# A change to a kernel

A Trainium2 kernel in raw Bass. Each change is traced through the code before it is run; then its result is given, and at the end why.

## The inputs

From the reference program:

~~~python
kernel_name = 'mk_conv_attn_hybrid_d2_conv_nhwc256_r4_ff904c'
~~~

The reference program's inputs, by name, type and shape:

~~~text
x: float32 [2, 16, 16, 64]
L0_conv_in_proj_w: float32 [64, 256]
L0_conv_conv_w: float32 [128, 128, 3, 3]
L0_conv_conv_b: float32 [128]
L0_conv_xproj_w: float32 [192, 128]
L0_conv_dt_w: float32 [4, 128, 16]
L0_conv_dt_b: float32 [4, 128]
L0_conv_A_logs: float32 [4, 128, 16]
L0_conv_Ds: float32 [4, 128]
L0_conv_out_proj_w: float32 [128, 64]
L1_attn_Wq: float32 [64, 64]
L1_attn_bq: float32 [64]
L1_attn_Wk: float32 [64, 64]
L1_attn_bk: float32 [64]
L1_attn_Wv: float32 [64, 64]
L1_attn_bv: float32 [64]
L1_ffn_router_w: float32 [8, 64]
L1_ffn_w1: float32 [8, 682, 64]
L1_ffn_w2: float32 [8, 64, 682]
L1_ffn_w3: float32 [8, 682, 64]
~~~

## The kernel

This version passes the check below. Parts that the changes do not touch are left out, as marked.

~~~python
import concourse.bass as bass
from concourse import mybir
from contextlib import ExitStack
FP32 = mybir.dt.float32
BF16 = mybir.dt.bfloat16
ALU = mybir.AluOpType
ACT = mybir.ActivationFunctionType
AX = mybir.AxisListType
B, H, W, C = 2, 16, 16, 64
L = H * W
T = B * L
P = 128
NT = T // P
D = 2 * C
N = 16
R = 16
K = 4
G = 32
E = 8
HID = 682
BODY = 4
LAG = 4
PAIRS = E // 2
STEPS = -(-2 * HID // P)
SHARED = HID // P
CUT = HID - SHARED * P
GROUPS = SHARED + 1
ORDER = [t for j in range(SHARED) for t in (j, SHARED + 1 + j)] + [SHARED]
TAPS = 9
# ... lines 30 to 42 stand in the diff
WIN = P + 4
NEG = -1.0e30
def hybrid_kernel(nc, x_grp, x_chan, x_tok, in_proj, conv_w, conv_b, xproj, dt_wb, a_logs, d_skip,
                  out_proj, w_qkv, w_router, w_up, w_down, out):
    ctx = ExitStack()
    with ctx:
        def sb(name, shape, dt=FP32):
            return ctx.enter_context(nc.sbuf_tensor(name, shape, dt))
        def sem(name):
            return ctx.enter_context(nc.semaphore(name))
        ps = ctx.enter_context(nc.psum_tensor("ps", [P, 8, 512], FP32))
        xg = sb("xg", [B * G, 2 * L])
        xc = sb("xc", [C, T])
        xt = sb("xt", [P, NT, C])
        w_in = sb("w_in", [C, 2 * D])
        w_conv = sb("w_conv", [D, TAPS, D])
        b_conv = sb("b_conv", [D, 1])
        w_xp = sb("w_xp", [D, K // 2, 2 * R + 4 * N])
        w_rep = sb("w_rep", [D, K, 3 * 2 * N])
        w_dt = sb("w_dt", [2 * R, K, D])
        w_xpT = sb("w_xpT", [2 * R, K // 2, D])
        w_comb = sb("w_comb", [D, K, D])
        b_dt = sb("b_dt", [D, K])
        a_log = sb("a_log", [D, K * N])
        a_exp = sb("a_exp", [D, K * N])
        a_neg = sb("a_neg", [D, K * N])
        dsk = sb("dsk", [D, K])
        w_out = sb("w_out", [D, C])
        wqkv = sb("wqkv", [C + 1, 3, C])
        w_rt = sb("w_rt", [C, E])
        wup = sb("wup", [2 * C, PAIRS, 2, HID])
        wdn = sb("wdn", [P, PAIRS, STEPS + 1, C])
        ident = sb("ident", [P, P])
        flip = sb("flip", [D, D])
# ... lines 77 to 79 left out
        rank = sb("rank", [P, E])
        st_g = sb("st_g", [B * G, 6])
        mr_g = sb("mr_g", [B * G, 2])
        sd_g = sb("sd_g", [B * G, 1])
        mr_c = sb("mr_c", [C, B, 2])
# ... lines 85 to 91 stand in the diff
        left = sb("left", [2 * 2 * N, T])
        delta = sb("delta", [D, K, T])
        du = sb("du", [D, 2, T])
        rings = sb("rings", [D, 4, BODY * T])
        da = rings[:, 0].rearrange("p (q b l) -> p q b l", q=BODY, b=B)
        hs, cs, hc = (rings[:, r].rearrange("p (q t) -> p q t", q=BODY) for r in (1, 2, 3))
        gated = rings[:].rearrange("p r (q t) -> p (r q) t", q=BODY)
        b_tok = sb("b_tok", [P, NT, 2, 2 * N])
        du_tok = sb("du_tok", [P, 2, NT, D])
        scaled = sb("scaled", [P, 2, NT, D])
        cb = sb("cb", [2 * N, T])
        cr = sb("cr", [D, ROWS, T])
        c_rows = nc.dram_tensor("c_rows", (K, N, T), FP32, kind="Internal").ap()
        yg = sb("yg", [D, T])
# ... lines 106 to 114 left out
        tnT = sb("tnT", [C + 1, T])
        wqkT = sb("wqkT", [C, 2, C + 1])
        w_qk = sb("w_qk", [C + 1, C + 1])
        qk = sb("qk", [C + 1, T])
# ... lines 119 to 124 left out
        fd = sb("fd", [P, T])
# ... lines 126 to 138 left out
        si = sb("si", [P, 2, T])
        ysb = sb("ysb", [P, T])
# ... lines 141 to 143 left out
        warm = sb("warm", [P, T], BF16)
        x_in, xc_in, xt_in, win_in, conv_in, prm_in, qkv_in, out_in = (
            sem(n) for n in ("x_in", "xc_in", "xt_in", "win_in", "conv_in", "prm_in", "qkv_in", "out_in"))
        up_in = [sem(f"up_in{i}") for i in range(PAIRS)]
        down_in = [sem(f"down_in{i}") for i in range(PAIRS)]
        stored = sem("stored")
        pool_step = sem("pool_step")
        dve_step = sem("dve_step")
        warm_set = sem("warm_set")
        dt_zero = sem("dt_zero")
        shared_zero = sem("shared_zero")
        pad_zero = sem("pad_zero")
        xp_in, dt_in = sem("xp_in"), sem("dt_in")
        xpT_ready, xpT_kept, comb_ready, comb_kept = (
            sem(n) for n in ("xpT_ready", "xpT_kept", "comb_ready", "comb_kept"))
        left_ready, last_weighted = sem("left_ready"), sem("last_weighted")
# ... lines 160 to 170 stand in the diff
            sem(n) for n in ("b_ready", "b_used", "c_ready", "c_kept", "da_ready", "scanned",
                             "weighted", "summed"))
        bt_ready, bt_kept, dut_ready, dut_kept, scaled_ready = (
            sem(n) for n in ("bt_ready", "bt_kept", "dut_ready", "dut_kept", "scaled_ready"))
        rows_kept, rows_out = sem("rows_kept"), sem("rows_out")
        row_in = [sem(f"row_in{i}") for i in range(ROWS)]
        y_ready, yg_ready, op_ready = (sem(n) for n in ("y_ready", "yg_ready", "op_ready"))
        var_ready, sdt_ready, tn_ready, tnT_ready, tnT_kept = (
            sem(n) for n in ("var_ready", "sdt_ready", "tn_ready", "tnT_ready", "tnT_kept"))
        wqkT_ready, wqkT_kept, wqk_ready, wqk_kept, tnT_kept_a = (
            sem(n) for n in ("wqkT_ready", "wqkT_kept", "wqk_ready", "wqk_kept", "tnT_kept_a"))
        qk_ready, v_ready, qk_kept_d, qk_kept_a, v_ones, v_kept, s_ready, mx_ready, pr_ready = (
            sem(n) for n in ("qk_ready", "v_ready", "qk_kept_d", "qk_kept_a", "v_ones", "v_kept", "s_ready",
                             "mx_ready", "pr_ready"))
        prT_ready, prT_kept_a, prT_kept_d, o_ready, fd_kept_d, fd_kept_a = (
            sem(n) for n in ("prT_ready", "prT_kept_a", "prT_kept_d", "o_ready", "fd_kept_d", "fd_kept_a"))
        fT_ready, lo_ready, lsub_ready, le_ready = (
            sem(n) for n in ("fT_ready", "lo_ready", "lsub_ready", "le_ready"))
        y_piece, y_turned, half_ready = (sem(n) for n in ("y_piece", "y_turned", "half_ready"))
        acc_set = sem("acc_set")
        up_ready, silu_ready, glu_ready, down_done, y_kept, yT_ready, y_added = (
            sem(n) for n in ("up_ready", "silu_ready", "glu_ready", "down_done", "y_kept", "yT_ready",
                             "y_added"))
# ... lines 194 to 204 stand in the diff
        def wait(eng, s, value):
            if isinstance(value, int) and value <= 0:
                return
            eng.wait_ge(s, value)
        def states_loop(body):
            for k in range(K):
# ... lines 211 to 217 stand in the diff
        PRM_IN = 16 * 4
        BANK_H, BANK_O = 0, 6
        @block.sync
        def _(sp):
            sp.dma_start(xg[:], x_grp).then_inc(x_in, 16)
            sp.dma_start(w_xp[:], xproj).then_inc(xp_in, 16)
            sp.dma_start(xc[:], x_chan).then_inc(xc_in, 16)
            sp.dma_start(w_in[:], in_proj).then_inc(win_in, 16)
            sp.dma_start(w_conv[:], conv_w).then_inc(conv_in, 16)
            sp.dma_start(b_conv[:], conv_b).then_inc(prm_in, 16)
            sp.dma_start(a_log[:], a_logs).then_inc(prm_in, 16)
            sp.dma_start(dsk[:], d_skip).then_inc(prm_in, 16)
            sp.dma_start(b_dt[:], dt_wb[R].rearrange("k d -> d k"), allow_slow_non_contiguous=True).then_inc(prm_in, 16)
            sp.dma_start(xt[:], x_tok).then_inc(xt_in, 16)
            sp.dma_start(w_out[:], out_proj).then_inc(out_in, 16)
            sp.dma_start(wqkv[:], w_qkv).then_inc(qkv_in, 16)
            sp.dma_start(w_rt[:], w_router).then_inc(qkv_in, 16)
            def load_up(pair):
                for which in range(2):
                    sp.dma_start(wup[which * C:(which + 1) * C, pair], w_up[:, pair, which]).then_inc(up_in[pair], 16)
            def load_down(pair):
                first, second, to = w_down[2 * pair], w_down[2 * pair + 1], wdn[:, pair]
                own = P - CUT
                full = (HID - own) // P
                last = HID - own - full * P
                for dst, src in (
                        (to[:, 0:SHARED, :], first[0:SHARED * P].rearrange("(j p) c -> p j c", p=P)),
                        (to[0:CUT, SHARED, :], first[SHARED * P:HID]),
                        (to[CUT:P, SHARED + 1, :], second[0:own]),
                        (to[:, SHARED + 2:SHARED + 2 + full, :],
                         second[own:own + full * P].rearrange("(j p) c -> p j c", p=P)),
# ... lines 249 to 265 stand in the diff
            sp.wait_ge(stored, 16 * B)
        @block.gpsimd
        def _(pool):
            done = [0]
            def step(ins):
                done[0] += 1
                ins.then_inc(pool_step, 1)
            def wait_steps():
                pool.wait_ge(pool_step, done[0])
            step(nc.gpsimd.memset(sel_grp[:], 0.0))
            step(nc.gpsimd.memset(ident[:], 0.0))
            step(nc.gpsimd.memset(sel_row[:], 0.0))
            step(nc.gpsimd.memset(flip[:], 0.0))
# ... lines 279 to 282 left out
            step(nc.gpsimd.affine_select(out=ident[:], in_=ident[:], compare_op=ALU.not_equal, fill=1.0,
                                         base=0, pattern=[[-1, P]], channel_multiplier=1))
            step(nc.gpsimd.affine_select(out=flip[:], in_=flip[:], compare_op=ALU.not_equal, fill=1.0,
                                         base=1 - D, pattern=[[1, D]], channel_multiplier=1))
# ... lines 287 to 297 left out
            for k in range(K):
                half, odd = k // 2, k % 2
                for col, row in [(0, 2 * R + N * odd), (N, 2 * R + 2 * N + N * odd)]:
                    for copy in range(3):
                        at = col + 2 * N * copy
                        step(nc.gpsimd.tensor_copy(w_rep[:, k, at:at + N], w_xp[:, half, row:row + N]))
# ... lines 304 to 306 left out
            for sign in (1, -1):
                wait_steps()
                step(nc.gpsimd.affine_select(out=band[:], in_=band[:], compare_op=ALU.is_ge, fill=NEG, base=REACH,
                                             pattern=[[sign * (L - WIN - P), 2], [sign, WIN]], channel_multiplier=-sign))
            step(nc.gpsimd.memset(pr[:], 0.0))
# ... lines 312 to 340 stand in the diff
            pool.wait_ge(part_kept, 2)
            nc.gpsimd.tensor_tensor(bc[2 * N:4 * N, 0, :], left[2 * N:4 * N], bc[2 * N:4 * N, 0, :], ALU.subtract).then_inc(part_kept, 1)
            pool.wait_ge(part_kept, 3)
            states_loop(body)
        @block.scalar
        def _(act):
            nc.scalar.preload_act_table_set("sqrt_and_others")
            act.wait_ge(dt_zero, 1)
            for odd in range(2):
                act.dma_start(w_dt[odd * R:(odd + 1) * R].rearrange("r (h o) d -> r h o d", o=2)[:, :, odd],
                              dt_wb[0:R].rearrange("r (h o) d -> r h o d", o=2)[:, :, odd]).then_inc(dt_in, 16)
            act.wait_ge(dve_step, 3)
            nc.scalar.activation(sd_g[:], mr_g[:, 1:2], ACT.Sqrt).then_inc(sd_ready, 1)
            act.wait_ge(xpT_ready, K // 2)
            nc.scalar.activation(w_xpT[:].rearrange("r h c -> r (h c)"), ps[0:2 * R, BANK_XPT, 0:K // 2 * D], ACT.Copy).then_inc(xpT_kept, 1)
# ... lines 356 to 358 left out
            for b in range(B):
                last = nc.scalar.activation(xpad[:, b, 1:H + 1, 1:W + 1],
                                            ps[:, 0, b * L:(b + 1) * L].rearrange("p (h w) -> p h w", h=H), ACT.Copy)
                last.then_inc(xi_padded, 1)
            act.wait_ge(xi_ready, 2)
# ... lines 364 to 403 stand in the diff
                    col = BODY * i + q
# ... lines 405 to 440 stand in the diff
                        nc.scalar.activation(wqkT[:].rearrange("d j c -> d (j c)"), ps[0:C, BANK_XP, 0:2 * (C + 1)],
                                             ACT.Copy).then_inc(wqkT_kept, 1)
                    elif n == QK_AT + 3:
# ... lines 444 to 450 stand in the diff
            act.wait_ge(var_ready, NT)
            nc.scalar.activation(sd[:], mv[:, :, 1], ACT.Sqrt, bias=eps[:]).then_inc(sdt_ready, 1)
            nc.scalar.preload_act_table_set("exp_and_others")
            act.wait_ge(tnT_ready, 2)
            nc.scalar.activation(tnT[0:C, L:T], ps[0:C, 3, 0:L], ACT.Copy).then_inc(tnT_kept_a, 1)
            act.wait_ge(qk_ready, 2)
            nc.scalar.activation(qk[:, L:T], ps[0:C + 1, 2, 0:L], ACT.Copy).then_inc(qk_kept_a, 1)
            for t in range(NT):
                act.wait_ge(mx_ready, t // 2 + 1)
                first = (t % 2) * (L - WIN)
                nc.scalar.activation(pr[:, t, first:first + WIN], ps[:, 5 + t // 2, (t % 2) * WIN:(t % 2 + 1) * WIN], ACT.Exp,
                                     bias=nm[:, t:t + 1]).then_inc(pr_ready, 1)
            act.wait_ge(prT_ready, NT)
            nc.scalar.activation(prT[:, NT - 1], ps[:, NT - 1, 0:2 * P], ACT.Copy).then_inc(prT_kept_a, 1)
            nc.scalar.preload_act_table_set("sqrt_and_others")
            act.wait_ge(var_ready, 2 * NT)
            nc.scalar.activation(sd[:], mv[:, :, 1], ACT.Sqrt, bias=eps[:]).then_inc(sdt_ready, 1)
            nc.scalar.preload_act_table_set("silu_and_others")
            act.wait_ge(fT_ready, 2)
            nc.scalar.activation(fd[:, L:T], ps[:, 7, 0:L], ACT.Copy).then_inc(fd_kept_a, 1)
            def keep_pair(pair):
                act.wait_ge(down_done, GROUPS * (pair + 1))
                wait(act, yT_ready, pair)
                nc.scalar.activation(ysb[:], ps[:, BANK_O + pair % 2, :], ACT.Copy).then_inc(y_kept, 1)
            for pair in range(PAIRS):
                for s in range(STEPS):
# ... lines 477 to 479 left out
                    wait(act, glu_ready, S - 1)
                    nc.scalar.activation(si[0:rows, S % 2, :], ps[0:rows, BANK_H + 2 * (S % 3), :],
                                         ACT.Silu).then_inc(silu_ready, 1)
                    if S == 7:
                        nc.scalar.preload_act_table_set("exp_and_others")
                        act.wait_ge(lsub_ready, 1)
                        nc.scalar.activation(le[:], lo[:], ACT.Exp).then_inc(le_ready, 1)
# ... lines 487 to 489 left out
            act.wait_ge(down_done, GROUPS * PAIRS)
            act.wait_ge(yT_ready, PAIRS - 1)
            for t in range(NT):
                nc.scalar.activation(ysb[:, t * P:(t + 1) * P], ps[:, BANK_O + (PAIRS - 1) % 2, t * P:(t + 1) * P],
                                     ACT.Copy).then_inc(y_piece, 1)
        @block.vector
        def _(dve):
# ... lines 497 to 514 left out
            for b in range(B):
                last = nc.vector.tensor_scalar(xn[:, b * L:(b + 1) * L], xc[:, b * L:(b + 1) * L], mr_c[:, b, 0:1],
                                               mr_c[:, b, 1:2], ALU.subtract, ALU.mult)
                last.then_inc(xn_ready, 1)
            nc.vector.memset(wdn[:, :, SHARED:SHARED + 2, :], 0.0).then_inc(shared_zero, 1)
            nc.vector.memset(da[:, :, :, 0:1], 0.0).then_inc(da_zero, 1)
# ... lines 521 to 527 stand in the diff
                chain(nc.vector.tensor_scalar(d_cross[:, half, :], ident[:], dsk[:, 2 * half:2 * half + 1], None, ALU.mult))
                nc.vector.scalar_tensor_tensor(d_cross[:, half, :], flip[:], dsk[:, 2 * half + 1:2 * half + 2],
                                               d_cross[:, half, :], ALU.mult, ALU.add).then_inc(diag_ready, 1)
            def step(ins):
                done[0] += 1
                ins.then_inc(dve_step, 1)
                return done[0]
            def body(k, i):
                if i == 0:
                    dve.wait_ge(du_ready, k + 1)
                def times_b(q):
                    n = k * N + BODY * i + q
                    if n in SCALED:
                        return
                    dve.wait_ge(b_ready, n + 1)
                    nc.vector.tensor_tensor(driven(q), driven(q), du[:, k % 2, :], ALU.mult).then_inc(b_used, 1)
                def scan(q):
                    n = k * N + BODY * i + q
                    dve.wait_ge(da_ready, n + 1)
                    if n in SCALED:
                        dve.wait_ge(b_ready, n + 1)
                    else:
                        dve.wait_ge(b_used, n + 1 - sum(m < n for m in SCALED))
# ... lines 551 to 563 stand in the diff
            nc.vector.tensor_tensor(left[:], ps[0:4 * N, BANK_XP, :], bc[0:4 * N, 0, :], ALU.subtract).then_inc(left_ready, 1)
            states_loop(body)
            dve.wait_ge(scanned, K * N)
            dve.wait_ge(row_in[row_slot(K * N - 1)], row_loads(K * N - 1))
            dve.wait_ge(summed, K * N - BODY)
            nc.vector.tensor_tensor(hc[:, BODY - 1], hs[:, BODY - 1], cr[:, row_slot(K * N - 1)], ALU.mult).then_inc(last_weighted, 1)
            dve.wait_ge(y_ready, 1)
            dve.wait_ge(z_done, 1)
            for b in range(B):
                one = slice(b * L, (b + 1) * L)
                nc.vector.tensor_tensor(yg[:, one], ps[:, BANK_Y, one], zs[:, one], ALU.mult).then_inc(yg_ready, 1)
# ... lines 575 to 579 left out
            def layer_norm(src, turn, last):
# ... lines 581 to 588 left out
                for b in range(B):
                    two = slice(2 * b, 2 * b + 2)
                    if turn == 1:
                        normed = nc.vector.tensor_tensor(tn[:, two], dm[:, two], rs[:, two].unsqueeze(2).broadcast_to([P, 2, C]),
                                                         ALU.mult)
                    else:
                        normed = nc.vector.tensor_tensor(
                            tn2[:, two], dm[:, two].unsqueeze(2).broadcast_to([P, 2, 2, C]),
                            rs[:, two].unsqueeze(2).unsqueeze(3).broadcast_to([P, 2, 2, C]), ALU.mult)
# ... lines 598 to 619 left out
            for b in range(B):
# ... lines 621 to 624 left out
                for t in (2 * b, 2 * b + 1):
                    normed = step(nc.vector.scalar_tensor_tensor(t2[:, t], o_b[:, t % 2, 0:C], rsum[:, t:t + 1], t1[:, t],
                                                                 ALU.mult, ALU.add))
# ... lines 628 to 641 left out
            def softmax():
# ... lines 643 to 645 left out
                chain(nc.vector.tensor_tensor(pb[:], le[:], over(g3[:], E), ALU.mult))
            def gate_step(S):
                if S == 8:
                    softmax()
                elif S == 9:
# ... lines 651 to 655 left out
                elif S == 11:
                    chain(nc.vector.tensor_tensor(oh1[:], key[:], over(g1[:], E), ALU.is_equal))
                    chain(nc.vector.scalar_tensor_tensor(pb2[:], oh1[:], -4.0, pb[:], ALU.mult, ALU.add))
                elif S == 12:
                    chain(nc.vector.tensor_reduce(m2[:], pb2[:], AX.X, ALU.max))
                    chain(nc.vector.tensor_tensor(key[:], pb2[:], over(m2[:], E), ALU.is_equal))
                elif S == 13:
                    chain(nc.vector.tensor_tensor(key[:], key[:], ranks, ALU.mult))
                    chain(nc.vector.tensor_reduce(g1[:], key[:], AX.X, ALU.max))
                elif S == 14:
                    chain(nc.vector.tensor_tensor(oh2[:], key[:], over(g1[:], E), ALU.is_equal))
                    chain(nc.vector.tensor_tensor(oh1[:], oh1[:], oh2[:], ALU.add))
                elif S == 15:
                    chain(nc.vector.tensor_tensor(g2[:], m1[:], m2[:], ALU.add))
                    chain(nc.vector.tensor_scalar(g2[:], g2[:], 1e-9, None, ALU.add))
                elif S == 16:
                    chain(nc.vector.reciprocal(g3[:], g2[:]))
                    chain(nc.vector.tensor_tensor(pb[:], pb[:], over(g3[:], E), ALU.mult))
                elif S == 17:
                    chain(nc.vector.tensor_tensor(gate[:], oh1[:], pb[:], ALU.mult))
            def add_pair(pair):
                dve.wait_ge(yT_ready, pair + 1)
                g_ap = gate[:, :, 2 * pair:2 * pair + 2].unsqueeze(3).broadcast_to([P, NT, 2, C])
                nc.vector.tensor_tensor(gy[:], ps[:, BANK_O + pair % 2, :].rearrange("p (t e c) -> p t e c", t=NT, e=2),
                                        g_ap, ALU.mult).then_inc(y_added, 1)
# ... lines 681 to 684 left out
            for pair in range(PAIRS):
                for s in range(STEPS):
# ... lines 687 to 691 left out
                    nc.vector.tensor_tensor(gated[0:rows, S % GATED, :], ps[0:rows, BANK_H + 2 * (S % 3) + 1, :],
                                            si[0:rows, S % 2, :], ALU.mult).then_inc(glu_ready, 1)
# ... lines 694 to 698 left out
                    if pair == PAIRS - 1 and s == 7:
                        chain(nc.vector.tensor_tensor(t1[:], acc[:, :, 0, :], acc[:, :, 1, :], ALU.add))
            def gate_last(t, e):
                at = 2 * (PAIRS - 1) + e
                return nc.vector.scalar_tensor_tensor((t2, res)[e][:, t], ps[:, t, e * C:(e + 1) * C], gate[:, t, at:at + 1],
                                                      (t1, t2)[e][:, t], ALU.mult, ALU.add)
# ... lines 705 to 713 left out
        def _(pe):
# ... lines 715 to 720 left out
            pe.wait_ge(pool_step, 7)
            for half in range(K // 2):
                nc.tensor.transpose(ps[0:2 * R, BANK_XPT, half * D:(half + 1) * D], w_xp[:, half, 0:2 * R], ident[:]).then_inc(xpT_ready, 1)
# ... lines 724 to 732 left out
            for half in range(K // 2):
                nc.tensor.matmul(ps[:, BANK_COMB, 2 * half * D:2 * (half + 1) * D], w_xpT[:, half, :],
                                 w_dt[:, 2 * half:2 * half + 2, :].rearrange("r k d -> r (k d)"), start=True,
# ... lines 736 to 738 left out
            for half in range(2):
                nc.tensor.matmul(ps[:, half, :], w_in[:, half * D:(half + 1) * D], xn[:], start=True,
                                 stop=True).then_inc(xi_ready, 1)
            pe.wait_ge(xi_padded, B)
            pe.wait_ge(conv_in, 16)
            for tap in range(TAPS):
                last = nc.tensor.matmul(ps[:, 2, :], w_conv[:, tap, :],
# ... lines 746 to 770 stand in the diff
                pe.wait_ge(scaled_ready, j + 1)
                for t in range(NT):
# ... lines 773 to 788 stand in the diff
                                 start=True, stop=True).then_inc(b_ready, 1)
            def body(k, i):
                if i == 0 and k:
                    pe.wait_ge(part_kept, 3 * (k + 1))
                for q in range(BODY):
                    n = k * N + BODY * i + q
                    if n >= BODY:
                        wait(pe, scanned, n - BODY + 1)
                        if n in SCALED:
# ... lines 798 to 805 stand in the diff
                                                    bc[:, k % 2, :], start=True, stop=True)
# ... lines 807 to 863 stand in the diff
                                        ident[0:C + 1, 0:C + 1]).then_inc(wqkT_ready, 1)
            def merge_qk():
# ... lines 866 to 878 stand in the diff
            project(0)
            pe.wait_ge(z_done, 1)
            for n in range(DIRECT):
                direct(BANKS_IN[n], n).then_inc(b_ready, 1)
                if n == 1:
                    for p in range(2):
                        last = direct(BANK_C + p, N + p)
                    last.then_inc(c_ready, 1)
            pe.wait_ge(part_kept, 3)
            pe.wait_ge(delta_ready, 1)
            spread_b(0, DIRECT)
            pe.wait_ge(diag_ready, K // 2)
            states_loop(body)
            for n in range(K * N - LAG, K * N):
# ... lines 893 to 901 left out
            for b in range(B):
                nc.tensor.matmul(ps[:, 5 + b, 0:2 * WIN], ident[:], band[:].rearrange("p t l -> p (t l)"), start=True,
                                 stop=True)
            keep_warm(8)
            for t in range(NT):
                pe.wait_ge(tn_ready, t // 2 + 1)
                last = nc.tensor.matmul(ps[0:C, 1 + 2 * (t // 2), (t % 2) * P:(t % 2 + 1) * P], tn[:, t, :], ident[:],
# ... lines 909 to 932 left out
            for t in range(NT):
                pe.wait_ge(pr_ready, t + 1)
                for kt in range(2):
                    last = nc.tensor.transpose(ps[:, t, kt * P:(kt + 1) * P], pr[:, t, kt * P:(kt + 1) * P], ident[:])
# ... lines 937 to 949 left out
            for t in range(NT):
                pe.wait_ge(tn_ready, B + t // 2 + 1)
                last = nc.tensor.transpose(ps[:, 6 + t // 2, (t % 2) * P:(t % 2 + 1) * P],
                                           tn2[:, t].rearrange("p a c -> p (a c)"), ident[:])
# ... lines 954 to 959 left out
            def ups(pair, s):
                S = STEPS * pair + s
                rows, at = tile_rows(s), ORDER[s] * P
                wait(pe, glu_ready, S - 2)
                for which in range(2):
                    weights = wup[which * C:(which + 1) * C, pair].rearrange("p e h -> p (e h)")
                    last = nc.tensor.matmul(ps[0:rows, BANK_H + 2 * (S % 3) + which, :], weights[:, at:at + rows],
                                            fd[which * C:(which + 1) * C, :], start=True, stop=True)
                last.then_inc(up_ready, 1)
            def downs(pair, j):
                pe.wait_ge(glu_ready, STEPS * pair + min(2 * j + 2, STEPS))
                if j == 0:
                    pe.wait_ge(down_in[pair], 16 * 5)
                    wait(pe, y_added, 2 * (pair - 2) + 1)
# ... lines 974 to 1005 left out
            for t in range(NT):
                pe.wait_ge(y_piece, t + 1)
                nc.tensor.transpose(ps[:, t, 0:P], ysb[:, t * P:(t + 1) * P], ident[:]).then_inc(y_turned, 1)
# ... lines 1009 to 1044 left out
~~~

## The check

Each version is built for the chip and then run in the instruction-level simulator with its race detector on. The run must end, and the outputs must be finite and agree with the reference within bounds. A version can fail by a data race, a semaphore race, a deadlock, NaN or inf, wrong values, a read of memory that it has not written, or a refusal by the build. The simulator fills memory that was never written with NaN and refuses most reads of bytes that still belong to an earlier tile.

## Change 1, to the kernel above

~~~diff
--- before.py
+++ after.py
@@ -30,13 +30,17 @@
 WARM_UP = 6
 GATED = 4 * BODY
 QK_AT = 3 * N
-DELTA_AT = [11, N + 2, 2 * N + 2]
-TIMES_AT = [13, N + 4, 2 * N + 4]
-BT_AT = 12
-DUT_AT = [N + 4, N + 14, 2 * N + 10]
-SCALED = [N + 8, N + 10, N + 12, N + 14, 2 * N + 6, 2 * N + 8, 2 * N + 10, 2 * N + 12, 2 * N + 14,
-          3 * N + 1, 3 * N + 3, 3 * N + 5, 3 * N + 7, 3 * N + 9, 3 * N + 11, 3 * N + 13]
+DELTA_AT = 11
+TIMES_AT = [13, N + 12, 2 * N + 12]
+PROJECT_AT = [5, N + 2, 2 * N + 2]
+TURN_AT = [1, N - 2, 2 * N - 2, 3 * N - 2]
+SCALED = [7, 9, 11, 15,
+          N + 1, N + 3, N + 7, N + 9, N + 11, N + 13, N + 15,
+          2 * N + 1, 2 * N + 3, 2 * N + 7, 2 * N + 9, 2 * N + 11, 2 * N + 13, 2 * N + 15,
+          3 * N + 1, 3 * N + 3, 3 * N + 5, 3 * N + 7, 3 * N + 8, 3 * N + 9, 3 * N + 11, 3 * N + 13, 3 * N + 15]
 SCALE_LEAD = 2
+ROWS_FROM = 4
+LOAD_AT = [N + 4, N + 14, 2 * N + 8, 3 * N + 2]
 DIRECT = 3
 ROWS = 6
 REACH = 3
@@ -85,7 +89,7 @@
         xn = sb("xn", [C, T])
         xpad = sb("xpad", [D, B, H + 2, W + 2])
         zs = sb("zs", [D, T])
-        u = sb("u", [D, K, T])
+        u = sb("u", [D, K // 2, T])
         d_cross = sb("d_cross", [D, K // 2, D])
         bc = sb("bc", [3 * 2 * N, 2, T], BF16)
         minus = sb("minus", [3 * 2 * N, 2 * 3 * 2 * N], BF16)
@@ -160,11 +164,11 @@
         da_zero = sem("da_zero")
         sd_ready, mr_ready, mrc_ready, mrc_copied, xn_ready = (
             sem(n) for n in ("sd_ready", "mr_ready", "mrc_ready", "mrc_copied", "xn_ready"))
-        flip_ready = sem("flip_ready")
         xi_ready, xi_padded, conv_ready, u_ready, turned_ready, z_done = (
             sem(n) for n in ("xi_ready", "xi_padded", "conv_ready", "u_ready", "turned_ready", "z_done"))
         proj_ready, rest_ready, part_kept = (
             sem(n) for n in ("proj_ready", "rest_ready", "part_kept"))
+        flip_ready, odd_kept = sem("flip_ready"), sem("odd_kept")
         aexp_ready, aneg_ready, diag_ready = (sem(n) for n in ("aexp_ready", "aneg_ready", "diag_ready"))
         dt_ready, delta_ready, du_ready = (sem(n) for n in ("dt_ready", "delta_ready", "du_ready"))
         b_ready, b_used, c_ready, c_kept, da_ready, scanned, weighted, summed = (
@@ -194,11 +198,13 @@
         def tile_rows(s):
             return min(P, 2 * HID - ORDER[s] * P)
         def row_slot(n):
-            return (n - N) % ROWS
+            return (n - ROWS_FROM) % ROWS
         def row_loads(n):
-            return 16 * ((n - N) // ROWS + 1)
+            return 16 * ((n - ROWS_FROM) // ROWS + 1)
         def groups_through(S):
             return GROUPS * (S // STEPS) + S % STEPS // 2 + 1
+        def of_odd(ap, odd):
+            return ap.rearrange("p (h o n) -> p h o n", h=K // 2, o=2)[:, :, odd, :]
         block = ctx.enter_context(nc.Block())
         def driven(q):
             return ps[:, BANKS_IN[q], :]
@@ -211,7 +217,8 @@
                 for i in range(N // BODY):
                     body(k, i)
         BANK_XP, BANK_C, BANK_Y = 2, 4, 6
-        BANK_DT = 7
+        BANKS_DT = (7, 4, 5, 2)
+        BANK_TURN = 4
         BANKS_IN = (0, 1, 3, 7)
         BANK_XPT, BANK_COMB = 3, 4
         BANK_WARM = 4
@@ -249,17 +256,17 @@
                         (to[0:last, SHARED + 2 + full, :], second[own + full * P:HID])):
                     sp.dma_start(dst, src).then_inc(down_in[pair], 16)
             sp.wait_ge(shared_zero, 1)
-            for pair in range(PAIRS):
-                load_up(pair)
-                load_down(pair)
-            for k in range(1, K):
-                sp.wait_ge(rows_kept, k)
+            for k in range(K):
+                sp.wait_ge(rows_kept, k + 1)
                 sp.dma_start(c_rows[k], cb[N:2 * N]).then_inc(rows_out, 16)
-                sp.wait_ge(rows_out, 16 * k)
-                for n in range(k * N, (k + 1) * N):
-                    if n >= N + ROWS:
+                sp.wait_ge(rows_out, 16 * (k + 1))
+                for n in range(max(k * N, ROWS_FROM), (k + 1) * N):
+                    if n >= ROWS_FROM + ROWS:
                         sp.wait_ge(weighted, n - ROWS + 1)
                     sp.dma_start(cr[:, row_slot(n)], c_rows[k, n % N:n % N + 1].broadcast_to([P, T])).then_inc(row_in[row_slot(n)], 16)
+                    if n in LOAD_AT:
+                        load_up(LOAD_AT.index(n))
+                        load_down(LOAD_AT.index(n))
             for b in range(B):
                 sp.wait_ge(half_ready, b + 1)
                 sp.dma_start(out[:, 2 * b:2 * b + 2, :], res[:, 2 * b:2 * b + 2, :]).then_inc(stored, 16)
@@ -312,29 +319,26 @@
             step(nc.gpsimd.memset(eps[:], 1e-5))
             def times_u(k):
                 pool.wait_ge(delta_ready, k + 1)
-                if k == 2:
-                    pool.wait_ge(turned_ready, 1)
-                else:
-                    pool.wait_ge(u_ready, (1, 2, 0, 3)[k])
-                nc.gpsimd.tensor_tensor(du[:, k % 2, :], delta[:, k, :], u[:, k, :], ALU.mult).then_inc(du_ready, 1)
+                pool.wait_ge(turned_ready, 1)
+                nc.gpsimd.tensor_tensor(du[:, k % 2, :], delta[:, k, :], u[:, k // 2, :], ALU.mult).then_inc(du_ready, 1)
             def body(k, i):
                 for q in range(BODY):
                     n = k * N + BODY * i + q
                     if n == K * N - 1:
                         break
                     wait(pool, scanned, n + 1)
-                    if k:
+                    if n >= ROWS_FROM:
                         pool.wait_ge(row_in[row_slot(n)], row_loads(n))
                     elif q % 2 == 0:
-                        pool.wait_ge(c_kept, BODY // 2 * i + q // 2 + 1)
+                        pool.wait_ge(c_kept, q // 2 + 1)
                     wait(pool, summed, n - BODY + 1)
-                    nc.gpsimd.tensor_tensor(hc[:, q], hs[:, q], cr[:, row_slot(n)] if k else cs[:, q], ALU.mult).then_inc(weighted, 1)
+                    nc.gpsimd.tensor_tensor(hc[:, q], hs[:, q], cr[:, row_slot(n)] if n >= ROWS_FROM else cs[:, q], ALU.mult).then_inc(weighted, 1)
                     if n in TIMES_AT:
                         times_u(k + 1)
             def by_columns(ap, inner):
                 return ap.rearrange(f"p (b {inner}) -> p b w h", b=B, h=H, w=W)
             pool.wait_ge(u_ready, 1)
-            nc.gpsimd.tensor_copy(by_columns(u[:, 2, :], "w h"), by_columns(u[:, 0, :], "h w")).then_inc(turned_ready, 1)
+            nc.gpsimd.tensor_copy(by_columns(u[:, 1, :], "w h"), by_columns(u[:, 0, :], "h w")).then_inc(turned_ready, 1)
             times_u(0)
             pool.wait_ge(left_ready, 1)
             nc.gpsimd.tensor_copy(bc[0:4 * N, 0, :], left[:]).then_inc(part_kept, 1)
@@ -364,40 +368,40 @@
             nc.scalar.activation(zs[:], ps[:, 1, :], ACT.Silu).then_inc(z_done, 1)
             nc.scalar.preload_act_table_set("exp_and_others")
             act.wait_ge(prm_in, PRM_IN)
-            nc.scalar.activation(a_exp[:], a_log[:], ACT.Exp).then_inc(aexp_ready, 1)
+            nc.scalar.activation(of_odd(a_exp[:], 0), of_odd(a_log[:], 0), ACT.Exp).then_inc(aexp_ready, 1)
             nc.scalar.preload_act_table_set("silu_and_others")
             act.wait_ge(conv_ready, 1)
             nc.scalar.activation(u[:, 0, :], ps[:, 2, :], ACT.Silu, bias=b_conv[:]).then_inc(u_ready, 1)
+            def keep_rows(k):
+                act.wait_ge(proj_ready, k + 1)
+                wait(act, rows_out, 16 * k)
+                nc.scalar.activation(cb[:], ps[0:2 * N, BANK_XP, :], ACT.Copy).then_inc(rows_kept, 1)
             def keep_part(k, part):
                 if part == 0:
-                    act.wait_ge(proj_ready, k + 1)
-                    wait(act, rows_out, 16 * (k - 1))
-                    nc.scalar.activation(cb[:], ps[0:2 * N, BANK_XP, :], ACT.Copy).then_inc(rows_kept, 1)
+                    keep_rows(k)
                 else:
                     act.wait_ge(rest_ready, 2 * (k - 1) + part)
                 nc.scalar.activation(bc[:, k % 2, :], ps[0:6 * N, BANK_XP, :], ACT.Copy).then_inc(part_kept, 1)
             def softplus(k):
                 act.wait_ge(dt_ready, k + 1)
-                nc.scalar.activation(delta[:, k, :], ps[:, BANK_XP if k else BANK_DT, :], ACT.Softplus, bias=b_dt[:, k:k + 1]).then_inc(delta_ready, 1)
+                nc.scalar.activation(delta[:, k, :], ps[:, BANKS_DT[k], :], ACT.Softplus, bias=b_dt[:, k:k + 1]).then_inc(delta_ready, 1)
             def scale_state(n):
                 j, k = SCALED.index(n), n // N
                 act.wait_ge(bt_kept, 1)
-                act.wait_ge(dut_kept, k)
+                act.wait_ge(dut_kept, k + 1)
                 if j >= 2:
                     act.wait_ge(b_ready, SCALED[j - 2] + 1)
                 for t in range(NT):
                     last = nc.scalar.activation(scaled[:, j % 2, t, :], du_tok[:, k % 2, t, :], ACT.Copy,
                                                 scale=b_tok[:, t, k // 2, k % 2 * N + n % N:k % 2 * N + n % N + 1])
                 last.then_inc(scaled_ready, 1)
-            def keep_flipped(k):
-                act.wait_ge(flip_ready, (k + 1) // 2)
-                nc.scalar.activation(u[:, k, :], ps[:, BANK_XP, :], ACT.Copy).then_inc(u_ready, 1)
             nc.scalar.preload_act_table_set("softplus")
             softplus(0)
             nc.scalar.preload_act_table_set("exp_and_others")
             def body(k, i):
                 if i == 0:
                     act.wait_ge(delta_ready, k + 1)
+                    act.wait_ge(aneg_ready, 1 + k % 2)
                 for q in range(BODY):
                     n = k * N + BODY * i + q
                     wait(act, scanned, n - BODY + 1)
@@ -405,36 +409,33 @@
                     nc.scalar.activation(da[:, q, :, 1:L],
                                          delta[:, k, :].rearrange("p (b l) -> p b l", b=B)[:, :, 1:L], ACT.Exp,
                                          scale=a_neg[:, k * N + col:k * N + col + 1]).then_inc(da_ready, 1)
-                    if q % 2 and k == 0:
-                        g = k * N // 2 + BODY // 2 * i + q // 2
+                    if n == 0:
+                        keep_rows(0)
+                    if q % 2 and n < ROWS_FROM:
                         two = slice(q - 1, q + 1)
-                        act.wait_ge(c_ready, g + 1)
-                        wait(act, weighted, k * N + BODY * i + q - BODY + 1)
+                        act.wait_ge(c_ready, q // 2 + 1)
                         nc.scalar.activation(cs[:, two], ps[:, BANK_C:BANK_C + 2, :], ACT.Copy).then_inc(c_kept, 1)
+                    if n - 1 in TURN_AT:
+                        j = TURN_AT.index(n - 1)
+                        act.wait_ge(dut_ready, j + 1)
+                        nc.scalar.activation(du_tok[:, j % 2].rearrange("p t d -> p (t d)"), ps[:, BANK_TURN if j else BANK_XP, :],
+                                             ACT.Copy).then_inc(dut_kept, 1)
+                    elif n == 4:
+                        act.wait_ge(bt_ready, 2)
+                        nc.scalar.activation(b_tok[:].rearrange("p t h n -> p (t h n)"), ps[:, BANK_XP, 0:NT * 4 * N],
+                                             ACT.Copy).then_inc(bt_kept, 1)
+                    for k_next, first in zip(range(1, K), PROJECT_AT):
+                        if n - first in (1, 3, 5):
+                            keep_part(k_next, (n - first) // 2)
                     if n + SCALE_LEAD in SCALED:
                         scale_state(n + SCALE_LEAD)
                     if n == 3:
-                        keep_flipped(1)
-                    elif n == N + 7:
-                        keep_flipped(3)
-                    elif n in (5, 7, 9):
-                        keep_part(1, (n - 5) // 2)
-                    elif n in (N + 9, N + 11, N + 13):
-                        keep_part(2, (n - N - 9) // 2)
-                    elif n in (2 * N + 5, 2 * N + 7, 2 * N + 9):
-                        keep_part(3, (n - 2 * N - 5) // 2)
-                    elif n == BT_AT + 2:
-                        act.wait_ge(bt_ready, 2)
-                        nc.scalar.activation(b_tok[:].rearrange("p t h n -> p (t h n)"), ps[:, BANK_XP, 0:NT * 4 * N],
-                                             ACT.Copy).then_inc(bt_kept, 1)
-                    elif n - 1 in DUT_AT:
-                        j = DUT_AT.index(n - 1)
-                        act.wait_ge(dut_ready, j + 1)
-                        nc.scalar.activation(du_tok[:, (j + 1) % 2].rearrange("p t d -> p (t d)"), ps[:, BANK_XP, :],
-                                             ACT.Copy).then_inc(dut_kept, 1)
-                    if n in DELTA_AT:
+                        act.wait_ge(odd_kept, 2)
+                        nc.scalar.activation(of_odd(a_exp[:], 1), of_odd(a_log[:], 1), ACT.Exp).then_inc(aexp_ready, 1)
+                    if n == DELTA_AT:
                         nc.scalar.preload_act_table_set("softplus")
-                        softplus(k + 1)
+                        for k_next in range(1, K):
+                            softplus(k_next)
                         nc.scalar.preload_act_table_set("exp_and_others")
                     if n == QK_AT + 1:
                         act.wait_ge(wqkT_ready, 2)
@@ -444,7 +445,6 @@
                         act.wait_ge(wqk_ready, 1)
                         nc.scalar.activation(w_qk[:], ps[0:C + 1, BANK_XP, 2 * P:2 * P + C + 1], ACT.Copy,
                                              scale=C ** -0.5).then_inc(wqk_kept, 1)
-            act.wait_ge(aneg_ready, 1)
             act.wait_ge(da_zero, 1)
             states_loop(body)
             nc.scalar.preload_act_table_set("sqrt_and_others")
@@ -521,7 +521,10 @@
             nc.vector.memset(tnT[C:C + 1, :], 1.0).then_inc(tnT_kept, 1)
             nc.vector.memset(v[:, :, C:C + 1], 1.0).then_inc(v_ones, 1)
             dve.wait_ge(comb_ready, K // 2)
-            nc.vector.tensor_copy(w_comb[:].rearrange("c k d -> c (k d)"), ps[:, BANK_COMB, :]).then_inc(comb_kept, 1)
+            combined = ps[:, BANK_COMB, :].rearrange("c (h o d) -> c h o d", h=K // 2, o=2)
+            w_by_half = w_comb[:].rearrange("c (h o) d -> c h o d", o=2)
+            nc.vector.tensor_copy(w_by_half[:, :, 0, :], combined[:, :, 0, :]).then_inc(comb_kept, 1)
+            nc.vector.tensor_copy(w_by_half[:, :, 1, :], combined[:, :, 1, ::-1]).then_inc(comb_kept, 1)
             dve.wait_ge(prm_in, PRM_IN)
             dve.wait_ge(pool_step, 8)
             for half in range(K // 2):
@@ -551,13 +554,19 @@
                     wait(dve, weighted, n - BODY + 1)
                     nc.vector.tensor_tensor_scan(hs[:, q, :], da[:, q].rearrange("p b l -> p (b l)"),
                                                  driven(q), 0.0, ALU.mult, ALU.add).then_inc(scanned, 1)
+                if k == 0 and i == 1:
+                    dve.wait_ge(aexp_ready, 2)
+                    nc.vector.tensor_scalar(of_odd(a_neg[:], 1), of_odd(a_exp[:], 1), -1.0, None, ALU.mult).then_inc(aneg_ready, 1)
                 times_b(0)
                 for q in range(1, BODY):
                     times_b(q)
                     scan(q - 1)
                 scan(BODY - 1)
             dve.wait_ge(aexp_ready, 1)
-            nc.vector.tensor_scalar(a_neg[:], a_exp[:], -1.0, None, ALU.mult).then_inc(aneg_ready, 1)
+            nc.vector.tensor_scalar(of_odd(a_neg[:], 0), of_odd(a_exp[:], 0), -1.0, None, ALU.mult).then_inc(aneg_ready, 1)
+            dve.wait_ge(flip_ready, 1)
+            nc.vector.tensor_copy(of_odd(a_log[:], 1), of_odd(ps[:, BANK_Y, 0:K * N], 1)).then_inc(odd_kept, 1)
+            nc.vector.tensor_copy(b_dt[:, 1::2], ps[:, BANK_Y, K * N + 1:K * N + K:2]).then_inc(odd_kept, 1)
             dve.wait_ge(proj_ready, 1)
             nc.vector.tensor_copy(bc[:, 0, :], ps[0:6 * N, BANK_XP, :]).then_inc(part_kept, 1)
             dve.wait_ge(part_kept, 1)
@@ -746,25 +755,29 @@
                                         xpad[:, :, tap // 3:tap // 3 + H, tap % 3:tap % 3 + W],
                                         start=(tap == 0), stop=(tap == TAPS - 1))
             last.then_inc(conv_ready, 1)
+            pe.wait_ge(prm_in, PRM_IN)
+            pe.wait_ge(pool_step, 8)
+            nc.tensor.matmul(ps[:, BANK_Y, 0:K * N], flip[:], a_log[:], start=True, stop=True)
+            nc.tensor.matmul(ps[:, BANK_Y, K * N:K * N + K], flip[:], b_dt[:], start=True, stop=True).then_inc(flip_ready, 1)
             def project(k):
-                nc.tensor.matmul(ps[0:6 * N, BANK_XP, :], w_rep[:, k, :], u[:, 2 * (k // 2), :], start=True,
+                nc.tensor.matmul(ps[0:6 * N, BANK_XP, :], w_rep[:, k, :], u[:, k // 2, :], start=True,
                                  stop=True).then_inc(proj_ready, 1)
             def take_off(k, part):
                 pe.wait_ge(part_kept, 3 * k + part)
                 nc.tensor.matmul(ps[0:6 * N, BANK_XP, :], minus[:, 6 * N * (part - 1):6 * N * part],
                                  bc[:, k % 2, :], start=False, stop=True, skip_group_check=True).then_inc(rest_ready, 1)
             def dt_product(k):
-                nc.tensor.matmul(ps[:, BANK_XP if k else BANK_DT, :], w_comb[:, k, :], u[:, 2 * (k // 2), :], start=True,
+                nc.tensor.matmul(ps[:, BANKS_DT[k], :], w_comb[:, k, :], u[:, k // 2, :], start=True,
                                  stop=True).then_inc(dt_ready, 1)
             def skip(half):
-                nc.tensor.matmul(ps[:, BANK_Y, :], d_cross[:, half, :], u[:, 2 * half, :], start=(half == 0), stop=False)
+                nc.tensor.matmul(ps[:, BANK_Y, :], d_cross[:, half, :], u[:, half, :], start=(half == 0), stop=False)
             def sum_state(q, n):
                 last_state = n == K * N - 1
                 if last_state:
                     pe.wait_ge(last_weighted, 1)
                 else:
                     pe.wait_ge(weighted, n + 1)
-                nc.tensor.matmul(ps[:, BANK_Y, :], ident[:], hc[:, q % BODY, :], start=False,
+                nc.tensor.matmul(ps[:, BANK_Y, :], (flip if n // N % 2 else ident)[:], hc[:, q % BODY, :], start=False,
                                  stop=last_state).then_inc(y_ready if last_state else summed, 1)
             def turn_scaled(n):
                 j = SCALED.index(n)
@@ -773,16 +786,17 @@
                     last = nc.tensor.transpose(driven(n % BODY)[:, t * P:(t + 1) * P], scaled[:, j % 2, t, :], ident[:])
                 last.then_inc(b_ready, 1)
             def b_by_token(half):
-                pe.wait_ge(delta_ready, 2)
+                pe.wait_ge(dut_kept, 1)
                 for t in range(NT):
                     at = (2 * t + half) * 2 * N
-                    last = nc.tensor.matmul(ps[:, BANK_XP, at:at + 2 * N], u[:, 2 * half, t * P:(t + 1) * P],
+                    last = nc.tensor.matmul(ps[:, BANK_XP, at:at + 2 * N], u[:, half, t * P:(t + 1) * P],
                                             w_xp[:, half, 2 * R:2 * R + 2 * N], start=True, stop=True)
                 last.then_inc(bt_ready, 1)
-            def turn_du(j):
-                pe.wait_ge(du_ready, j + 2)
+            def turn_du(k):
+                pe.wait_ge(du_ready, k + 1)
                 for t in range(NT):
-                    last = nc.tensor.transpose(ps[:, BANK_XP, t * P:(t + 1) * P], du[:, (j + 1) % 2, t * P:(t + 1) * P], ident[:])
+                    last = nc.tensor.transpose(ps[:, BANK_TURN if k else BANK_XP, t * P:(t + 1) * P], du[:, k % 2, t * P:(t + 1) * P],
+                                               ident[:])
                 last.then_inc(dut_ready, 1)
             def spread_b(k, n):
                 nc.tensor.matmul(driven(n % BODY), sel_row[:, n % N:n % N + 1].broadcast_to([6 * N, D]), bc[:, k % 2, :],
@@ -798,8 +812,8 @@
                             turn_scaled(n)
                         else:
                             spread_b(k, n)
-                    if q % 2 == 0 and 0 < n < N:
-                        wait(pe, c_kept, k * N // 2 + BODY // 2 * i + q // 2)
+                    if n == 2:
+                        pe.wait_ge(c_kept, 1)
                         for p in (q, q + 1):
                             last = nc.tensor.matmul(ps[:, BANK_C + p % 2, :],
                                                     sel_row[:, N + BODY * i + p:N + BODY * i + p + 1].broadcast_to([6 * N, D]),
@@ -807,57 +821,45 @@
                         last.then_inc(c_ready, 1)
                     if n >= LAG:
                         sum_state(q - LAG, n - LAG)
-                    if n == 2:
-                        flip_channels(0)
+                    if n in TURN_AT:
+                        j = TURN_AT.index(n)
+                        if j == 0:
+                            pe.wait_ge(rows_kept, 1)
+                            pe.wait_ge(left_ready, 1)
+                        else:
+                            pe.wait_ge(dut_kept, j)
+                            pe.wait_ge(delta_ready, 2)
+                        turn_du(j)
+                    elif n == 2:
+                        pe.wait_ge(odd_kept, 2)
+                        skip(0)
                     elif n == 3:
-                        skip(0)
-                    elif n == 5:
                         pe.wait_ge(turned_ready, 1)
+                        for half in range(K // 2):
+                            b_by_token(half)
+                    elif n == 4:
                         skip(1)
-                    elif n == 4:
-                        pe.wait_ge(u_ready, 2)
-                        project(1)
+                    elif n in PROJECT_AT:
+                        pe.wait_ge(bt_kept, 1)
+                        if n > N:
+                            pe.wait_ge(delta_ready, 4)
+                        project(1 + PROJECT_AT.index(n))
+                    elif n - 2 in PROJECT_AT:
+                        take_off(1 + PROJECT_AT.index(n - 2), 1)
+                    elif n - 4 in PROJECT_AT:
+                        take_off(1 + PROJECT_AT.index(n - 4), 2)
                     elif n in (6, 8):
-                        take_off(1, (n - 4) // 2)
-                    elif n == 10:
+                        pe.wait_ge(c_kept, 2)
+                        dt_product(n // 2 - 2)
+                    elif n == DELTA_AT:
                         pe.wait_ge(part_kept, 6)
-                        dt_product(1)
-                    elif n in (BT_AT, BT_AT + 1):
-                        b_by_token(n - BT_AT)
-                    elif n == N + 1:
-                        pe.wait_ge(bt_kept, 1)
-                        dt_product(2)
-                    elif n == DUT_AT[0]:
-                        pe.wait_ge(delta_ready, 3)
-                        turn_du(0)
-                    elif n == N + 6:
-                        pe.wait_ge(dut_kept, 1)
-                        flip_channels(1)
-                    elif n == N + 8:
-                        pe.wait_ge(u_ready, 3)
-                        project(2)
-                    elif n in (N + 10, N + 12):
-                        take_off(2, (n - N - 8) // 2)
-                    elif n == DUT_AT[1]:
-                        pe.wait_ge(part_kept, 9)
-                        turn_du(1)
-                    elif n == 2 * N + 1:
-                        pe.wait_ge(dut_kept, 2)
                         dt_product(3)
-                    elif n == 2 * N + 4:
-                        pe.wait_ge(delta_ready, 4)
-                        project(3)
-                    elif n in (2 * N + 6, 2 * N + 8):
-                        take_off(3, (n - 2 * N - 4) // 2)
-                    elif n == DUT_AT[2]:
-                        pe.wait_ge(part_kept, 12)
-                        turn_du(2)
                     elif n == QK_AT:
                         transpose_qk()
                     elif n == QK_AT + 2:
                         merge_qk()
             def transpose_qk():
-                pe.wait_ge(dut_kept, 3)
+                pe.wait_ge(part_kept, 3 * K)
                 pe.wait_ge(qkv_in, 32)
                 for j in range(2):
                     nc.tensor.transpose(ps[0:C, BANK_XP, j * (C + 1):(j + 1) * (C + 1)], wqkv[:, j, :],
@@ -866,13 +868,11 @@
                 pe.wait_ge(wqkT_kept, 1)
                 nc.tensor.matmul(ps[0:C + 1, BANK_XP, 2 * P:2 * P + C + 1], wqkT[:, 0, :], wqkT[:, 1, :], start=True,
                                  stop=True).then_inc(wqk_ready, 1)
-            def flip_channels(half):
-                nc.tensor.matmul(ps[:, BANK_XP, :], flip[:], u[:, 2 * half, :], start=True, stop=True).then_inc(flip_ready, 1)
             pe.wait_ge(u_ready, 1)
             def direct(bank, column):
                 return nc.tensor.matmul(ps[:, bank, :], w_rep[:, 0, column:column + 1].broadcast_to([D, D]), u[:, 0, :],
                                         start=True, stop=True)
-            pe.wait_ge(comb_kept, 1)
+            pe.wait_ge(comb_kept, 2)
             pe.wait_ge(mrc_copied, 1)
             dt_product(0)
             pe.wait_ge(pool_step, 13 + 6 * K)
~~~

### Trace

1. Hunks in order.
- Constants: DELTA_AT becomes 11, TIMES_AT [13,28,44], PROJECT_AT [5,18,34], TURN_AT [1,14,30,46], SCALED grows to 27 states, ROWS_FROM 4, LOAD_AT [20,30,40,50].
- `u` shrinks to [D, 2, T]. `odd_kept` is new. Row slots count from 4. `of_odd` is new. BANKS_DT = (7,4,5,2), BANK_TURN = 4.
- SP: rows of all k through DRAM, weight loads spread among them.
- Pool: `du` from `u[:, k // 2]`, `cr` used from n=4.
- ACT: even then odd a_exp, `keep_rows`, du_tok and b_tok copies, three softplus at n=11.
- DVE: w_comb odd halves reversed, a_neg in two parts, flipped a_log and b_dt.
- PE: flips of parameters into bank 6, flip matrix in `sum_state`, new schedule.

2. Mathematics. Odd directions previously used channels flipped, u[:,1] = flip·u0. Now du for odd k uses unflipped u, so the state partition is d' = D-1-d. A, dt bias and w_comb columns must be reversed: `flip[:]` on a_log gives a_log[D-1-d]; `combined[:, :, 1, ::-1]` reverses d; b_dt is flipped through `K * N + 1:K * N + K:2`, columns 65 and 67, so k=1,3. The summed output needs the flip back, which `(flip if n // N % 2 else ident)` gives. `d_cross` is unchanged: ident·dsk even plus flip·dsk odd, output at unflipped rows. Built from untouched dsk, it agrees. B and C do not depend on the channel: project used u[:, 2*(k//2)] before, now u[:, k//2]. The layout holds.

3. Even and odd views. `of_odd` on a_log [D,64] picks k = 2h+o. Even a_exp reads even columns; DVE writes odd columns of a_log after flip_ready, disjoint from the ACT read. The PE read of all a_log precedes flip_ready. The ACT odd Exp waits odd_kept 2. b_dt odd columns are read by softplus(1) after odd_kept 2 at n=3. softplus(0) reads column 0 only. `b_dt[:,1::2]` writes columns 1,3, disjoint bytes.

4. Bank 6 at start. Does start=True of b_dt's matmul harm a_log's data? It clears bits, not data. `skip(0)` uses start=True after odd_kept 2. Good. Before that, sum_state(0) occurs at n=4, after skip(0) at n=2. skip(1) at n=4 comes after sum_state(0,0), accumulating either way. The last sum_state uses stop.
The two flip matmuls are fp32 exact products by 1.0 sums; fp32 passes suffice as before.

5. Order of DVE prelude. DVE waits comb_ready, copies w_comb, diag, aexp_ready 1, flip_ready 1. PE flip needs prm_in, pool_step 8 and follows the conv. Conv needs xi_padded from ACT, xn from DVE, all earlier. ACT aexp waits only prm_in. No cycle. PE then waits u_ready, comb_kept 2: DVE's copies do not need PE. Fine. Diag is before flip_ready on DVE, needs pool_step 8 only.

6. Does the DVE read of bank 6 collide? PE between flip_ready and n=2 does not write bank 6 until odd_kept 2. BANK_XPT 3 and COMB 4 reads: bank 4 is next written by direct(BANK_C) after comb_kept 2. The warm bank is 4 too; `keep_warm` placements are left out, unchanged.

7. PE prelude: dt_product(0) to bank 7; project(0) to bank 2, with u_ready 1 seen. direct 0,1,2 into banks 0,1,3; C columns 0,1 into banks 4,5; part_kept 3, delta_ready 1, spread_b(0,3) into bank 7 after softplus read it. diag_ready.

8. part_kept counting for k=0: DVE copies bc (1), the Pool copies left (2), subtract (3). Meanwhile ACT `keep_rows(0)` reads bank 2 at n=0, and DVE reads bank 2 for bc and left. Could ACT and DVE be in bank 2 at once? ACT's keep_rows is after activation n=0, which needs aneg_ready 1 and da_zero. In DVE order: a_neg, odd copies, wait proj_ready, copy bc from bank 2, `left`. ACT after aneg_ready does activation n=0 and reads bank 2 while DVE may read it. Is that a read-read collision? The skill page on PSUM says reads against reads collide on the chip. Previously keep_part(0)... the before code has no `keep_rows(0)` at all; bank 2 at that time was read by DVE only. Now ACT: softplus(0) waits dt_ready 1; then delta_ready; n=0 Exp; keep_rows waits proj_ready 1 and no DVE event. DVE waits proj_ready 1, copies bc, then waits part_kept 1 and subtracts into left. Nothing orders DVE's `ps[0:6 * N, BANK_XP, :]` read against ACT's `ps[0:2 * N, BANK_XP, :]` read: same bank, quadrant 0. Whether the detector flags read-read is to be weighed. The check's text names a PSUM bank conflict; other places in the passing code are a guide.

9. Precedent for read-read in the passing code: two engines on one bank. At the ending, `prT` banks differ. `nc.scalar.activation(tnT...ps[0:C, 3` and a DVE counterpart use bank 1. fd: ACT bank 7, DVE presumably 6. ups: ACT reads BANK_H+2*(S%3), DVE +1. keep_pair reads BANK_O bank while add_pair waits yT_ready. All but the last pair keep banks apart, but that could be for speed. No printed line shows overlapping reads. In the old code xi_ready: ACT copies bank 0, other bank 1. So tolerance is undetermined.

10. Timing of the suspicion. After proj_ready, ACT does softplus (dt_ready precedes proj), a table load, Exp n=0, then reads. PE's project(0) follows dt_product(0). DVE's bc copy takes roughly 0.6 µs after proj_ready; then left waits part_kept 1 and Pool's copy is after left. ACT's softplus and load take over 2 µs. By time they seldom overlap, though unordered. A detector of happens-before for reads would ordinarily ignore read-read pairs; an in-time conflict check would need overlap.

11. PE bank 2 reuse. At n=1 TURN: waits rows_kept 1 and left_ready 1, du_ready 1; writes bank 2. The DVE bc read is before left. Good. ACT at n=2: dut_ready 1, copies du_tok, dut_kept 1. PE n=3: b_by_token waits dut_kept 1, turned_ready; bank 2 columns 0:256. ACT at n=4 waits bt_ready 2, bt_kept 1. PE n=5 waits bt_kept, project(1). ACT n=6: keep_part(1,0), n=8, n=10; take_off at 7, 9 wait part_kept 4, 5. n=11 PE waits part_kept 6, dt_product(3) in bank 2. ACT n=11 softplus 1..3. PE n=18 waits delta_ready 4, project(2). Good.

12. Deadlock at n=11: ACT at n=11 blocks DVE scans of n=12 only until dt_product(3). PE n=11 passes scanned ≥ 8, summing n=7 needs weighted 8. Pool weighted n needs row_in. Fine. ACT's keep_part at n=10 needs take_off at PE 9, needs scanned 6. ACT at n=10 waits scanned 7. Fine.
n=3 on ACT: scale_state(7) is not until n=5: j=0 waits bt_kept 1, dut_kept 1. odd_kept 2 precedes.

13. Banks 4 and 5: C states 2,3 at PE n=2 wait c_kept 1; ACT at n=1 copies states 0,1, n=3 copies 2,3, c_kept 2. PE n=3..: c_ready at n=2. PE n=6,8: c_kept 2, dt_product(1) in bank 4, (2) in bank 5. turn at n=14: delta_ready 2, dut_kept 1, du_ready 2 (Pool after weighted 13). Bank 4. ACT reads at n=15. dut 2 for n=30: du_ready 3 after n=28. n=46: du_ready 4 after n=44. du ring: times_u(2) at n=28 overwrites du[0], read by DVE times_b for k=0, done since scanned 29; PE turn_du(0) done. times_u(1) writes du[1] first. times_u(3) at 44 overwrites du[1], PE turn at 14 done, as dut_kept 2 was needed for later scaled states. du_tok[k%2]: ACT writes j=2 at n=31 into du_tok[0], but scale_state for k=0 n=15 ended at ACT n=13, and ACT's wait for scanned 28 at n=31 covers it through scaled_ready and b_ready. j=1 at 15 fills du_tok[1] for k=1. scale_state(17) at n=15: order in body puts du_tok first; dut_kept waits k+1 = 2. Good. scale_state(33) at n=31: dut_kept 3; du_tok copy same trip. scale_state(31) at n=29 before overwriting at 47. scale_state(49) at 47 fits; 47 scaled at 45. PE has to issue turn_du(3) at n=46 while ACT n=47 needs scanned 44. Fine. PE n=14: turn_du(1) needs Pool weighted 13, which needs scanned 14 (n=13). PE has issued b for n=13 in trip 13. ok; n=30 needs weighted 28, fine.

14. PE body's `if i == 0 and k: pe.wait_ge(part_kept, 3 * (k + 1))` at n=16 needs 6, n=32 needs 9, n=48 needs 12. keep_part(2) at ACT n=19,21,23. keep_part(3) at 35,37,39. OK. bc[:,k%2]: k=2 writes bc[0] at 19, k=0's spreads finished, C at n=2 read. k=3 writes bc[1] at 35: last k=1 spread, n≤30, done since ACT 35 waits scanned 32.

15. cb and DRAM: keep_rows(1) waits rows_out 16; cb rewritten. keep_rows(0) no wait. rows_kept k+1. SP k=1 waits rows_kept 2 while finishing rows up to n=15, needing weighted 10 — ACT n=6 rows_kept 2 is early. ACT keep_rows(2) at n=19 waits rows_out 32: SP reaches that after n=15's issue, needing weighted 10. Fine; keep_rows(3) at 35 waits 48: SP after n=31, weighted 26. Fine.
SP startup: k=0 needs shared_zero then rows_kept 1. Waits row 4: slots 0..5 for 4..9. n=10 waits weighted 5. Last DVE read uses row_slot(63)=5, row_loads = 16*(59//6+1)=160; loads to slot 5: 9,15,...,63 = 10. Good. Slot reuse of cr[n-6]: weighted n-5. For n=10: weighted 5 means n≤4 done. Good.

16. hc/cs: Pool cs at n<4; c_kept q//2+1. ACT copies cs at n=1 and n=3. Count: `1 + k % 2`. aexp_ready 2 comes at ACT n=3, before which ACT needs nothing of DVE n≥4. Good. The DVE wait at i==1 follows the scan of 3. ACT n=3 needs c_ready 2 (PE n=2 needs c_kept 1), dut etc. PE n=2 waits odd_kept. Good. The odd a_neg write versus ACT reads of even columns: disjoint.

17. SCALED accounting: b_used for n not scaled counts n+1 minus earlier scaled. b_ready cumulative includes turn_scaled. scale_state j>=2 waits b_ready SCALED[j-2]+1 for the ring of 2. PE trip issues n, turn_scaled(n) waits scaled_ready j+1. ACT makes it at n-2, waiting scanned n-5. SCALED 56 and 57: scale at 54, 55; j for 57 waits b_ready of 55+1 = 56: PE issues 55 needing scanned 52. ACT trip 55 waits scanned 52. Fine. j at 56 waits b_ready 54+... SCALED[j-2]=53. Fine. 63: scaled at 61.
b_tok for n 7: `b_tok[:, t, k // 2, ...]` holds unflipped B, u by token. Good; du_tok for odd k is in d' order. `driven` gets [d', tok]. Consistent.

18. u[:, 1] from Pool's turned copy; project(2) reads u[:,1] after turned_ready at n=3. times_u waits turned_ready itself: Pool→Pool across same partitions, fine. dt_product(2) at n=8 likewise.
Pool times_u(0) now waits turned_ready, its own earlier op. Pool delta_ready 1 okay.

19. transpose_qk waits part_kept 12 = 3*K; bank 2 read done. qkv_in loaded early. Weight loads: down_in of SP at n=50; all issued. SP's LOAD down writes wdn after shared_zero. `gated` and wup separate. Pool step 13+6K unchanged. wait on proj: ACT's n=1 c_ready: last inc c_ready 1 in the prelude.

20. Negative-stride operand `1, ::-1` on a DVE PSUM read: fp32, element step −1, legal by the ISA's signed step; the Trainium skill measured a backwards SBUF step. The result is a single-engine PSUM read.

21. Weighing: no value fault, deadlock or unwritten read was found. The riskiest access is ACT's `keep_rows(0)` on bank 2 beside DVE's reads; `pe.wait_ge(left_ready, 1)` and `rows_kept` close the write side, and only an unordered read pair remains. The forecast is a pass, with a bank-conflict race as the alternative.

Verdict before the run: it passes the check (chance of passing: 77 in 100).

### Result

The version failed with a data race.

~~~text
PsumBankConflict: PSUM bank conflict (core 0): Activation READ(ps) and the earlier DVE READ(ps) both use PSUM bank 2, partitions 0-31, and nothing orders them: the earlier instruction is DVE instruction #24 and engine Activation is only synchronized with DVE instructions through #21.
Prior Instruction I-1176 : DVE TensorCopy wait:S[proj_ready]>=1 out=[dt.bfloat16@bc_set:[[1024, 96], [1, 512]]] in=[dt.float32@ps_set+1024:[[4096, 96], [1, 512]]]  update:S[part_kept]++1
Current Instruction I-594 : ACT Activation wait:S[proj_ready]>=1 out=[dt.float32@cb_set:[[512, 32], [1, 512]]] in=[dt.float32@ps_set+1024:[[4096, 32], [1, 512]], 0, 1, 0] func=ActivationFunctionType.Copy  update:S[rows_kept]++1
~~~

## Trying a fix

Step 8 of the trace found this pair: Activation I-594, `keep_rows(0)`, and DVE I-1176, the `bc` copy, read bank 2, partitions 0-31, each behind only `proj_ready`. The DVE's subtraction into `left` reads the bank unordered too, so Activation has to wait for `left_ready`, which follows both.

~~~diff
--- before.py
+++ after.py
@@ -411,4 +411,5 @@
                                          scale=a_neg[:, k * N + col:k * N + col + 1]).then_inc(da_ready, 1)
                     if n == 0:
+                        act.wait_ge(left_ready, 1)
                         keep_rows(0)
                     if q % 2 and n < ROWS_FROM:
~~~

The subtraction that raises `left_ready` is issued after the DVE waits for its own `bc` copy, so one wait orders both bank-2 reads before I-594. The DVE reaches it without `rows_kept`, `c_kept` or any state's decay, so no cycle of waits arises. Later readers of bank 2 stand behind PE writes that wait for the earlier reader. The remaining risk is a second fault in the new schedule that this early stop hid. Chance of passing: 85 in 100.

The patched version passed the check.

The run confirms that `act.wait_ge(left_ready, 1)` removes the reported conflict and that none it had hidden stops the check; the patched version was not run on a chip. It cures the fault: both DVE reads of bank 2 end before `keep_rows(0)` starts. It gives up only the overlap of that copy, and of the work that waits for it, with those reads.

## Why change 1 failed

By the Trainium skill's PSUM page, two engines in one bank and quadrant at once collide, reads against reads included. Before the change, ACT's first read of bank 2 after `project(0)` was `keep_flipped(1)`. It waited for `flip_ready`, which PE raised only after `part_kept` 3, and Pool raised that after `left_ready`.

On a chip the harm is possible whenever the reads overlap: the page reports error 1004 and wrong data for colliding reads. Whether they overlap in this kernel is not run; ACT's softplus, table load and Exp come first.

The trace in hindsight. Step 8 found the exact pair and asked the right question. Steps 9 and 10 then let it go: "tolerance is undetermined", and "A detector of happens-before for reads would ordinarily ignore read-read pairs". That was assumed. Step 8's "The check's text names a PSUM bank conflict" is not so: the check's text names a data race. The skill page includes reads against reads, so an unordered pair was already a finding. Step 10's estimated times order nothing.

Step 5 has two smaller slips that hide no fault. "DVE's copies do not need PE" is false, since they wait for `comb_ready`, which PE raises earlier. The `d_cross` work does not need "pool_step 8 only": it also waits for `prm_in`. Neither wait closes a cycle.

Step 21 named "an unordered read pair" and still forecast a pass. The printed `pe.wait_ge(left_ready, 1)` at `TURN_AT[0]` guards only PE's write and gives ACT no edge before `keep_rows(0)` at n=0. The patched version puts that same wait on ACT.

To carry over. When a change gives a second engine a read of a PSUM bank and quadrant that another engine reads after the same producer's semaphore, require a semaphore, or a chain of them, from one reader to the other; sharing the producer's wait does not order them, and reads against reads count as a conflict.
